# A change to a kernel

A Trainium2 kernel in raw Bass. Each change is traced through the code before it is run; then its result is given, and at the end why.

## The inputs

The reference program's inputs, by name, type and shape:

~~~text
x: float32 [8, 256, 256]
ctx_768: float32 [8, 77, 192]
L0_xattn_Wq: float32 [256, 256]
L0_xattn_bq: float32 [256]
L0_xattn_Wk: float32 [192, 256]
L0_xattn_bk: float32 [256]
L0_xattn_Wv: float32 [192, 256]
L0_xattn_bv: float32 [256]
L0_xattn_Wo: float32 [256, 256]
L0_xattn_bo: float32 [256]
L0_ffn_router_w: float32 [256, 8]
L0_ffn_router_b: float32 [8]
L0_ffn_expert_w: float32 [8, 256, 256]
L0_ffn_expert_b: float32 [8, 256]
~~~

## The kernel

This version passes the check below. Parts that the changes do not touch are left out, as marked.

~~~python
from contextlib import ExitStack
import numpy as np
import concourse.bass as bass
from concourse import mybir
ALU = mybir.AluOpType
ACT = mybir.ActivationFunctionType
F32 = mybir.dt.float32
BF16 = mybir.dt.bfloat16
AX_X = mybir.AxisListType.X
P = 128
TWO_BF16_ONES = float(np.array([0x3F803F80], np.uint32).view(np.float32)[0])
def xattn_moe_kernel(nc, x, ctx_in, wq, bq, wk, bk, wv, bv, wo, bo, router_w, router_b, expert_w, expert_b, out):
    B, SQ, DM = x.shape
    _, SK, DC = ctx_in.shape
    NE = router_w.shape[1]
    HEADS = 16
    DH = DM // HEADS
    C = DM // P
    HC = P // DH
    T = SQ // P
    NT = B * T
    CC = 2
    DCC = DC // CC
    U = HEADS // 2
    HB = B // 2
    EPS = 1e-5
    QBLK, KBLK = (0, 0, 0, 1, 1, 2), (0, 1, 2, 0, 1, 0)
    NBLK = len(QBLK)
    QRING = 4
    SCALE = DH ** -0.5
    assert DM == 256 and SQ == 256 and T == 2 and C == 2 and B % 2 == 0
    x_v = x.rearrange("b (p i) d -> b p i d", i=T)
    out_v = out.rearrange("b (p i) d -> b p i d", i=T)
    q_dram = nc.dram_tensor("q_parts", (B, 3, DM, SQ), BF16, kind="Internal").ap()
    k_dram = nc.dram_tensor("k_parts", (3, DM, B * SK), BF16, kind="Internal").ap()
    with ExitStack() as ctx:
        def sb(name, shape, dt=F32):
            return ctx.enter_context(nc.sbuf_tensor(name, shape, dt))
        def sem(name):
            return ctx.enter_context(nc.semaphore(name))
        NBANK = 4
        bank = [ctx.enter_context(nc.psum_tensor(f"bank{i}", [P, 512], F32)) for i in range(NBANK)]
        s_ps = [ctx.enter_context(nc.psum_tensor(f"s_ps{i}", [P, 512], F32)) for i in range(2)]
        pv_ps = [ctx.enter_context(nc.psum_tensor(f"pv_ps{i}", [P, 512], F32)) for i in range(2)]
        ident = sb("ident", [P, P])
        identb = sb("identb", [P, P], BF16)
        iota_e = sb("iota_e", [P, NE])
        minus_half = sb("minus_half", [P, T])
        wq_sb = sb("wq_sb", [P, C, DM])
        wk_sb = sb("wk_sb", [DCC, CC, DM])
        wv_sb = sb("wv_sb", [DCC, CC, DM])
        wo_sb = sb("wo_sb", [P, C, DM])
        wr_sb = sb("wr_sb", [P, C, NE])
        we_sb = sb("we_sb", [P, C, NE, DM])
# ... lines 55 to 61 left out
        be_sb = sb("be_sb", [P, NE, DM])
        ctx_sb = sb("ctx_sb", [SK, B, DC])
        ctxT = sb("ctxT", [DCC, CC, B * SK])
        KROWS = NBLK * DH + 2
        kT = sb("kT", [P, C, B * SK])
        kr = sb("kr", [P, C, B * SK])
        kpart = sb("kpart", [P, 3, C, B * SK], BF16)
        kst = sb("kst", [KROWS, HEADS, B * SK], BF16)
        q32 = sb("q32", [P, C, SQ])
        qr = sb("qr", [P, C, SQ])
# ... lines 72 to 74 left out
        x_sb = sb("x_sb", [P, B, T, DM])
# ... lines 76 to 88 left out
        stats2 = sb("stats2", [P, B, T, 6])
        mv2 = sb("mv2", [P, B, T, 2])
        rstd2 = sb("rstd2", [P, B, T])
        xn2 = sb("xn2", [P, T, DM])
        xn2T = sb("xn2T", [P, C, B * SQ])
        lg = sb("lg", [P, NT, NE])
        lgm = sb("lgm", [P, NT, NE])
        elg = sb("elg", [P, NT, NE])
        lmx = sb("lmx", [P, NT])
        idx = sb("idx", [P, NT])
        cand = sb("cand", [P, NT, NE])
        gate = sb("gate", [P, NT])
        ohg = sb("ohg", [P, NT, NE])
        names = ("zeroed ident sel vaug_z vaug_set kst_ones probs_z wq wk wv bcol ctx wo bo router we be bqs bvb "
                 "ctxT ctxT_sb kT kT_sb kh kr km kl kwr krd xT xT_sb q q_sb qh qr qm ql nmrow "
                 "v v_sb bn1 ag1 var1 rstd1 xn1 bvo bo2 xbias mx smax nmh nml nm nm_sb "
                 "scores exp pv pv_sb oT rec onorm aT aT_sb wo_ps x2 bn2 ag2 var2 rstd2 xn2 x2T x2T_sb "
                 "lg_ps lg rt elg ffn acc out").split()
        S = {n: sem("s_" + n) for n in names}
        s_qwr = [sem(f"s_qwr{i}") for i in range(2)]
        s_qrd = [sem(f"s_qrd{i}") for i in range(QRING)]
        s_xload = [sem(f"s_xload{b}") for b in range(B)]
        FRONT, MAXI, BACK = 3, 1, -1
        STEPS = range(-FRONT, B + 2)
        def valid(b):
            return 0 <= b < B
        def jobs_at(step, u):
            m, f, k = step + MAXI, step + FRONT, step + BACK
            plan = {
                0: [("x2T", k - 1, 0), ("mx", m, 0), ("mx", m, 1), ("mx", m, 2)],
                1: [("mx", m, 3), ("mx", m, 4)],
                2: [("oT", k, 0), ("oT", k, 1), ("lg", k - 1, 0)],
                3: [("mx", m, 5), ("mx", m, 6), ("mx", m, 7)],
                4: [("aT", k, 0), ("v", f, 0)],
                5: [("nm", m, 0), ("wo", k, 0)],
                6: [("xT", f, 0)] + ([("bvo", step + 2, 0)] if step == -2 else []),
                7: [("q", f, 0)],
            }[u]
            return [j for j in plan if valid(j[1])]
        order = [j for step in STEPS for u in range(U) for j in jobs_at(step, u)]
        bank_of = {j: bank[n % NBANK] for n, j in enumerate(order)}
        before = {j: (order[n - NBANK] if n >= NBANK else None) for n, j in enumerate(order)}
        def freed_by(job):
            kind, b, k = job
            return {"mx": (S["smax"], 8 * b + k + 1), "nm": (S["nm_sb"], b + 1), "wo": (S["x2"], b + 1),
                    "x2T": (S["x2T_sb"], b + 1), "lg": (S["lg"], b + 1), "oT": (S["onorm"], T * b + k + 1),
                    "aT": (S["aT_sb"], b + 1), "xT": (S["xT_sb"], b + 1), "q": (S["q_sb"], C * (b + 1)),
                    "v": (S["v_sb"], b + 1), "bvo": (S["bo2"], 1)}[kind]
        block = ctx.enter_context(nc.Block())
        @block.sync
        def _(sp):
            sp.dma_start(x_sb[:, 0], x_v[0]).then_inc(s_xload[0], 16)
            sp.dma_start(wq_sb[:], wq.rearrange("(c p) n -> p c n", p=P)).then_inc(S["wq"], 16)
            for b in range(1, 4):
                sp.dma_start(x_sb[:, b], x_v[b]).then_inc(s_xload[b], 16)
            sp.dma_start(wo_sb[:], wo.rearrange("(c p) n -> p c n", p=P)).then_inc(S["wo"], 16)
            sp.dma_start(bo_sb[:], bo.unsqueeze(0).broadcast_to([P, DM])).then_inc(S["bo"], 16)
            sp.wait_ge(S["kl"], 1)
            sp.dma_start(k_dram.rearrange("t (c p) k -> p t c k", p=P), kpart[:]).then_inc(S["kwr"], 16)
            sp.wait_ge(S["kwr"], 16)
            for i, part in enumerate(KBLK):
                sp.dma_start(kst[i * DH:(i + 1) * DH],
                             k_dram[part].rearrange("(h d) k -> d h k", d=DH)).then_inc(S["krd"], 16)
            for b in range(4, B):
                sp.dma_start(x_sb[:, b], x_v[b]).then_inc(s_xload[b], 16)
            for step in STEPS:
                m, f = step + MAXI, step + FRONT
                if valid(m):
                    sp.wait_ge(S["nm_sb"], m + 1)
                    if m >= QRING:
                        sp.wait_ge(S["scores"], U * (m - QRING + 1))
                    for a in range(2):
                        sp.dma_start(qst[NBLK * DH + a:NBLK * DH + a + 1, m % QRING],
                                     nmaxT[a * HEADS:(a + 1) * HEADS, :]).then_inc(S["nmrow"], 16)
                if valid(f):
                    sp.wait_ge(S["ql"], f + 1)
                    sp.dma_start(q_dram[f].rearrange("t (c p) s -> p t c s", p=P), qpart[:, f % 2]).then_inc(s_qwr[f % 2], 16)
                    if f >= QRING:
                        sp.wait_ge(S["scores"], U * (f - QRING + 1))
                    sp.wait_ge(s_qwr[f % 2], 16 * (f // 2 + 1))
                    for i, part in enumerate(QBLK):
                        sp.dma_start(qst[i * DH:(i + 1) * DH, f % QRING],
                                     q_dram[f, part].rearrange("(h d) s -> d h s", d=DH)).then_inc(s_qrd[f % QRING], 16)
                if step == 0:
                    for c in range(C):
                        sp.dma_start(we_sb[:, c], expert_w[:, c * P:(c + 1) * P, :].rearrange("e p n -> p e n")).then_inc(S["we"], 16)
                    sp.dma_start(be_sb[:].rearrange("p e n -> p (e n)"),
                                 expert_b.rearrange("e n -> (e n)").unsqueeze(0).broadcast_to([P, NE * DM])).then_inc(S["be"], 16)
            for b in range(B):
                sp.wait_ge(S["acc"], 2 * NE * T * (b + 1))
                sp.dma_start(out_v[b], x_sb[:, b]).then_inc(S["out"], 16)
            sp.wait_ge(S["out"], 16 * B)
        @block.gpsimd
        def _(pool):
            g = nc.gpsimd
            g.memset(ident[:], 0.0).then_inc(S["zeroed"], 1)
            g.memset(identb[:], 0.0).then_inc(S["zeroed"], 1)
            g.memset(minus_half[:], -0.5).then_inc(S["zeroed"], 1)
            pool.wait_ge(S["zeroed"], 3)
            for m in (ident, identb):
                g.affine_select(out=m[:], in_=m[:], compare_op=ALU.not_equal, fill=1.0, base=0,
                                pattern=[[-1, P]], channel_multiplier=1).then_inc(S["ident"], 1)
            g.iota(iota_e[:], pattern=[[1, NE]], base=0, channel_multiplier=0,
                   allow_small_or_imprecise_dtypes=True).then_inc(S["ident"], 1)
            def norm1(b):
                pool.wait_ge(S["var1"], b + 1)
                g.tensor_tensor(rstd[:, b, :], mv[:, b, :, 1], minus_half[:], ALU.pow).then_inc(S["rstd1"], 1)
                pool.wait_ge(S["rstd1"], b + 1)
                if b >= 1:
                    pool.wait_ge(S["xT"], b)
                for i in range(T):
                    g.tensor_scalar(xn[:, i], x_sb[:, b, i], mv[:, b, i, 0:1], rstd[:, b, i:i + 1],
                                    ALU.add, ALU.mult).then_inc(S["xn1"], 1)
            norm1(0)
            g.memset(vaug[:], 0.0).then_inc(S["vaug_z"], 1)
            pool.wait_ge(S["vaug_z"], 1)
            g.memset(vaug[:, :, :, DH:DH + 1], 1.0).then_inc(S["vaug_set"], 1)
            for step in STEPS:
                k, f = step + BACK, step + FRONT
                if step >= 0 and valid(step):
                    pool.wait_ge(S["bo2"], 1)
                    pool.wait_ge(S["xn1"], T * (step + 1))
                    g.tensor_tensor(x_sb[:, step], x_sb[:, step], bo_sb[:].unsqueeze(1).broadcast_to([P, T, DM]),
                                    ALU.add).then_inc(S["xbias"], 1)
                if valid(k):
                    pool.wait_ge(S["var2"], k + 1)
                    g.tensor_tensor(rstd2[:, k, :], mv2[:, k, :, 1], minus_half[:], ALU.pow).then_inc(S["rstd2"], 1)
                    pool.wait_ge(S["rstd2"], k + 1)
                    if k >= 1:
                        pool.wait_ge(S["x2T"], k)
                    for i in range(T):
                        g.tensor_scalar(xn2[:, i], x_sb[:, k, i], mv2[:, k, i, 0:1], rstd2[:, k, i:i + 1],
                                        ALU.add, ALU.mult).then_inc(S["xn2"], 1)
                if valid(f):
                    pool.wait_ge(S["qm"], f + 1)
                    g.tensor_tensor(qpart[:, f % 2, 2], qr[:], qpart[:, f % 2, 1], ALU.subtract).then_inc(S["ql"], 1)
                if valid(f + 1):
                    norm1(f + 1)
        @block.scalar
        def _(act):
            a = nc.scalar
            act.dma_start(ctx_sb[:], ctx_in.rearrange("b s d -> s b d")).then_inc(S["ctx"], 16)
            act.dma_start(wk_sb[:], wk.rearrange("(c p) n -> p c n", p=DCC)).then_inc(S["wk"], 16)
            for bias, bias_sb in ((bk, bk_sb), (bq, bq_sb), (bv, bv_sb)):
                act.dma_start(bias_sb[:], bias.rearrange("(c p) -> p c", p=P),
                              allow_slow_non_contiguous=True).then_inc(S["bcol"], 16)
            act.dma_start(wv_sb[:], wv.rearrange("(c p) n -> p c n", p=DCC)).then_inc(S["wv"], 16)
            act.dma_start(wr_sb[:], router_w.rearrange("(c p) n -> p c n", p=P)).then_inc(S["router"], 16)
# ... lines 237 to 254 left out
            def take_xT(b):
                act.wait_ge(S["xT"], b + 1)
                if b >= 1:
                    act.wait_ge(S["q"], b)
                a.copy(xnT[:].rearrange("p c s -> p (c s)"), bank_of["xT", b, 0][:]).then_inc(S["xT_sb"], 1)
# ... lines 260 to 281 left out
            def take_pv(b, half):
                act.wait_ge(S["pv"], 4 * b + 2 * half + 2)
                if b >= 1:
                    act.wait_ge(S["oT"], T * b)
                a.copy(rawT[:, 2 * half:2 * half + 2, :].rearrange("p q s -> p (q s)"), pv_ps[half][:]).then_inc(S["pv_sb"], 1)
            def take_aT(b):
                act.wait_ge(S["aT"], b + 1)
                if b >= 1:
                    act.wait_ge(S["wo_ps"], b)
                a.copy(attnT[:].rearrange("p c s -> p (c s)"), bank_of["aT", b, 0][:]).then_inc(S["aT_sb"], 1)
            def take_x2T(b):
                act.wait_ge(S["x2T"], b + 1)
                a.copy(xn2T[:, :, b * SQ:(b + 1) * SQ],
                       bank_of["x2T", b, 0][:].rearrange("p (c s) -> p c s", c=C)).then_inc(S["x2T_sb"], 1)
            for step in STEPS:
                m, f, k = step + MAXI, step + FRONT, step + BACK
                for u in range(U):
                    if valid(step):
# ... lines 300 to 305 left out
                        a.activation(probs[0:SK, n % 4].rearrange("p r s -> p (r s)"), s_ps[n % 2][0:SK, :],
                                     ACT.Exp).then_inc(S["exp"], 1)
                    if u == 0 and valid(k):
                        take_pv(k, 1)
                    if u == 0 and valid(k - 1):
                        take_x2T(k - 1)
                    if u == 4:
                        if valid(step):
# ... lines 314 to 321 left out
                        take_xT(f)
                    if u == 7 and valid(f):
                        take_q(f)
            act.wait_ge(S["rt"], 2)
            a.activation(elg[:], lgm[:], ACT.Exp).then_inc(S["elg"], 1)
        @block.vector
        def _(dve):
            v = nc.vector
            def moments(b, stats_, mv_, n):
                for i in range(T):
                    v.bn_stats(stats_[:, b, i, :], x_sb[:, b, i, :]).then_inc(S["bn" + n], 1)
                for i in range(T):
                    dve.wait_ge(S["bn" + n], T * b + i + 1)
# ... lines 335 to 338 left out
            def first_moments(b):
                dve.wait_ge(s_xload[b], 16)
                moments(b, stats, mv, "1")
            def key_parts():
                dve.wait_ge(S["kh"], 1)
                v.tensor_tensor(kr[:], kT[:], kpart[:, 0], ALU.subtract).then_inc(S["kr"], 1)
                dve.wait_ge(S["kr"], 1)
                v.tensor_copy(kpart[:, 1], kr[:]).then_inc(S["km"], 1)
                dve.wait_ge(S["km"], 1)
                v.tensor_tensor(kpart[:, 2], kr[:], kpart[:, 1], ALU.subtract).then_inc(S["kl"], 1)
            def query_parts(b):
                dve.wait_ge(S["qh"], b + 1)
                if b >= 1:
                    dve.wait_ge(S["ql"], b)
                v.tensor_tensor(qr[:], q32[:], qpart[:, b % 2, 0], ALU.subtract).then_inc(S["qr"], 1)
                dve.wait_ge(S["qr"], b + 1)
                v.tensor_copy(qpart[:, b % 2, 1], qr[:]).then_inc(S["qm"], 1)
            def maxima(b, parts):
                for k in parts:
                    i, grp = k // 4, k % 4
                    dve.wait_ge(S["mx"], 8 * b + k + 1)
                    if b >= 1 and k == 0:
                        dve.wait_ge(S["nml"], b)
                    v.tensor_reduce(smax[:, i, 4 * grp:4 * grp + 4],
                                    bank_of["mx", b, k][:, 0:4 * SK].rearrange("p (h k) -> p h k", k=SK),
                                    AX_X, ALU.max).then_inc(S["smax"], 1)
# ... lines 365 to 385 left out
            def residual(b):
                dve.wait_ge(S["wo_ps"], b + 1)
                dve.wait_ge(S["xbias"], b + 1)
                v.tensor_tensor(x_sb[:, b], bank_of["wo", b, 0][:].rearrange("p (i d) -> p i d", i=T),
                                x_sb[:, b], ALU.add).then_inc(S["x2"], 1)
                dve.wait_ge(S["x2"], b + 1)
                moments(b, stats2, mv2, "2")
            def logits(b):
                dve.wait_ge(S["lg_ps"], b + 1)
                v.tensor_tensor(lg[:, T * b:T * b + T],
                                bank_of["lg", b, 0][:, 0:T * NE].rearrange("p (i e) -> p i e", i=T),
                                br_sb[:].unsqueeze(1).broadcast_to([P, T, NE]), ALU.add).then_inc(S["lg"], 1)
            first_moments(0)
            v.memset(probs[64:P], 0.0).then_inc(S["probs_z"], 1)
            v.memset(kst[NBLK * DH:KROWS].rearrange("p h k -> p (h k)").bitcast(F32), TWO_BF16_ONES).then_inc(S["kst_ones"], 1)
            for step in STEPS:
                m, f, k = step + MAXI, step + FRONT, step + BACK
                if valid(m):
                    maxima(m, range(0, 5))
                if valid(k):
                    divide(k)
                if valid(k - 1):
                    if k == 1:
                        dve.wait_ge(S["router"], 32)
                    logits(k - 1)
                if valid(m):
                    maxima(m, range(5, 8))
                    neg_max(m)
                if valid(k):
                    residual(k)
                if f == 0:
                    key_parts()
                if valid(f):
                    query_parts(f)
                if valid(f + 1):
                    first_moments(f + 1)
                if step == -2:
                    dve.wait_ge(S["bvo"], 1)
                    dve.wait_ge(S["bo"], 16)
                    v.tensor_tensor(bo_sb[:], bank_of["bvo", 0, 0][:, 0:DM], bo_sb[:], ALU.add).then_inc(S["bo2"], 1)
            dve.wait_ge(S["lg"], B)
            dve.wait_ge(S["ident"], 3)
            v.tensor_reduce(lmx[:], lg[:], AX_X, ALU.max).then_inc(S["rt"], 1)
            dve.wait_ge(S["rt"], 1)
            v.tensor_tensor(lgm[:], lg[:], lmx[:].unsqueeze(2).broadcast_to([P, NT, NE]), ALU.subtract).then_inc(S["rt"], 1)
            dve.wait_ge(S["rt"], 2)
            v.tensor_scalar(cand[:], lgm[:], 0.0, float(NE), ALU.is_lt, ALU.mult).then_inc(S["rt"], 1)
            dve.wait_ge(S["rt"], 3)
            v.tensor_tensor(cand[:], cand[:], iota_e[:].unsqueeze(1).broadcast_to([P, NT, NE]), ALU.add).then_inc(S["rt"], 1)
            dve.wait_ge(S["rt"], 4)
            v.tensor_reduce(idx[:], cand[:], AX_X, ALU.min).then_inc(S["rt"], 1)
            dve.wait_ge(S["rt"], 5)
            v.tensor_tensor(ohg[:], cand[:], idx[:].unsqueeze(2).broadcast_to([P, NT, NE]), ALU.is_equal).then_inc(S["rt"], 1)
            dve.wait_ge(S["elg"], 1)
            v.tensor_reduce(gate[:], elg[:], AX_X, ALU.add).then_inc(S["rt"], 1)
            dve.wait_ge(S["rt"], 7)
            v.reciprocal(gate[:], gate[:]).then_inc(S["rt"], 1)
            dve.wait_ge(S["rt"], 8)
            v.tensor_tensor(ohg[:], ohg[:], gate[:].unsqueeze(2).broadcast_to([P, NT, NE]), ALU.mult).then_inc(S["rt"], 1)
            dve.wait_ge(S["rt"], 9)
            dve.wait_ge(S["be"], 16)
            n = 0
            for t in range(NT):
                y = x_sb[:, t // T, t % T, :]
                for e in range(NE):
                    if n:
                        dve.wait_ge(S["acc"], n)
                    v.scalar_tensor_tensor(out=y, in0=be_sb[:, e, :], scalar=ohg[:, t, e:e + 1], in1=y,
                                           op0=ALU.mult, op1=ALU.add).then_inc(S["acc"], 1)
                    n += 1
                    g = (NE // 2) * t + e // 2
                    dve.wait_ge(S["ffn"], g + 1)
                    dve.wait_ge(S["acc"], n)
                    v.scalar_tensor_tensor(out=y, in0=bank[g % NBANK][:, (e % 2) * DM:(e % 2 + 1) * DM],
                                           scalar=ohg[:, t, e:e + 1], in1=y,
                                           op0=ALU.mult, op1=ALU.add).then_inc(S["acc"], 1)
                    n += 1
        @block.tensor
        def _(pe):
# ... lines 465 to 486 left out
            def job(j):
# ... lines 488 to 548 left out
                elif kind == "x2T":
                    pe.wait_ge(S["xn2"], T * (b + 1))
                    for c in range(C):
                        for i in range(T):
                            last = transpose(dst[:, c * SQ + i * P:c * SQ + (i + 1) * P],
                                             xn2[:, i, c * P:(c + 1) * P], ident[:])
                    last.then_inc(S["x2T"], 1)
                else:
                    pe.wait_ge(S["x2T_sb"], b + 1)
                    for i in range(T):
                        for c in range(C):
                            last = m_(dst[:, i * NE:(i + 1) * NE], xn2T[:, c, b * SQ + i * P:b * SQ + (i + 1) * P],
                                      wr_sb[:, c, :], start=(c == 0), stop=(c == C - 1))
                    last.then_inc(S["lg_ps"], 1)
            def scores(b, u):
                n = U * b + u
                if n >= 2:
                    pe.wait_ge(S["exp"], n - 1)
                if u == 0:
                    pe.wait_ge(S["nmrow"], 32 * (b + 1))
                for r in range(2):
                    last = m_(s_ps[n % 2][0:SK, r * SQ:(r + 1) * SQ], kst[:, 2 * u + r, b * SK:(b + 1) * SK],
                              qst[:, b % QRING, 2 * u + r, :], start=True, stop=True)
                last.then_inc(S["scores"], 1)
            def weighted(g):
                b, q = g // 4, g % 4
                pe.wait_ge(S["exp"], 2 * g + 2)
                if g >= 4:
                    pe.wait_ge(S["pv_sb"], g // 2 - 1)
                for j in range(4):
                    last = m_(pv_ps[q // 2][32 * j:32 * j + 32, (q % 2) * SQ:(q % 2 + 1) * SQ], vaug[:, b, 4 * q + j, :],
                              probs[:, (2 * g + j // 2) % 4, j % 2, :], start=True, stop=True)
                last.then_inc(S["pv"], 1)
            for step in STEPS:
                if step == -MAXI:
                    pe.wait_ge(S["krd"], 16 * NBLK)
                if step == 0:
                    pe.wait_ge(S["kst_ones"], 1)
                    pe.wait_ge(S["router"], 32)
                for u in range(U):
                    if valid(step):
# ... lines 590 to 592 left out
                        weighted(g)
                    for j in jobs_at(step, u):
                        job(j)
            pe.wait_ge(S["we"], 16 * C)
            for n in range(1, NBANK + 1):
                pe.wait_ge(*freed_by(order[-n]))
            for t in range(NT):
                for e2 in range(NE // 2):
                    g = (NE // 2) * t + e2
                    if g >= NBANK:
                        pe.wait_ge(S["acc"], 4 * (g - NBANK) + 4)
                    for c in range(C):
                        last = m_(bank[g % NBANK][:], xn2T[:, c, t * P:(t + 1) * P],
                                  we_sb[:, c, 2 * e2:2 * e2 + 2, :].rearrange("p e n -> p (e n)"),
                                  start=(c == 0), stop=(c == C - 1))
                    last.then_inc(S["ffn"], 1)
_INS = ['x', 'ctx_768', 'L0_xattn_Wq', 'L0_xattn_bq', 'L0_xattn_Wk', 'L0_xattn_bk', 'L0_xattn_Wv', 'L0_xattn_bv',
        'L0_xattn_Wo', 'L0_xattn_bo', 'L0_ffn_router_w', 'L0_ffn_router_b', 'L0_ffn_expert_w', 'L0_ffn_expert_b']
_OUTS = [((8, 256, 256), 'float32')]
def kernel(**inputs):
# ... lines 613 to 618 left out
    for name in _INS:
        a = _np.ascontiguousarray(inputs[name])
        arrays[f"in_{name}_dram"] = a
        args.append(nc.dram_tensor(f"in_{name}_dram", a.shape, _mybir.dt.from_np(a.dtype), kind="ExternalInput").ap())
    for i, (shape, dtype) in enumerate(_OUTS):
        dt = _mybir.dt.from_np(_np.dtype(dtype))
        args.append(nc.dram_tensor(f"out_{i}_dram", shape, dt, kind="ExternalOutput").ap())
# ... lines 626 to 630 left out
~~~

## The check

Each version is built for the chip and then run in the instruction-level simulator with its race detector on. The run must end, and the outputs must be finite and agree with the reference within bounds. A version can fail by a data race, a semaphore race, a deadlock, NaN or inf, wrong values, a read of memory that it has not written, or a refusal by the build. The simulator fills memory that was never written with NaN and refuses most reads of bytes that still belong to an earlier tile.

## Change 1, to the kernel above

~~~diff
--- before.py
+++ after.py
@@ -6,6 +6,8 @@
 ACT = mybir.ActivationFunctionType
 F32 = mybir.dt.float32
 BF16 = mybir.dt.bfloat16
+I32 = mybir.dt.int32
+U32 = mybir.dt.uint32
 AX_X = mybir.AxisListType.X
 P = 128
 TWO_BF16_ONES = float(np.array([0x3F803F80], np.uint32).view(np.float32)[0])
@@ -28,10 +30,16 @@
     NBLK = len(QBLK)
     QRING = 4
     SCALE = DH ** -0.5
+    RB = B - 2
+    RT = RB * T
+    ST = RT + NE - 1
+    XRING, YRING = 6, 4
     assert DM == 256 and SQ == 256 and T == 2 and C == 2 and B % 2 == 0
     x_v = x.rearrange("b (p i) d -> b p i d", i=T)
     out_v = out.rearrange("b (p i) d -> b p i d", i=T)
     q_dram = nc.dram_tensor("q_parts", (B, 3, DM, SQ), BF16, kind="Internal").ap()
+    sorted_x = nc.dram_tensor("sorted_x", (ST * P, DM), F32, kind="Internal").ap()
+    sorted_y = nc.dram_tensor("sorted_y", (ST * P, DM), F32, kind="Internal").ap()
     k_dram = nc.dram_tensor("k_parts", (3, DM, B * SK), BF16, kind="Internal").ap()
     with ExitStack() as ctx:
         def sb(name, shape, dt=F32):
@@ -46,6 +54,11 @@
         identb = sb("identb", [P, P], BF16)
         iota_e = sb("iota_e", [P, NE])
         minus_half = sb("minus_half", [P, T])
+        before_me = sb("before_me", [P, P], BF16)
+        all_ones = sb("all_ones", [P, P], BF16)
+        upto = sb("upto", [P, NE, NE])
+        iota_t = sb("iota_t", [P, ST])
+        iota_rows = sb("iota_rows", [P, RT])
         wq_sb = sb("wq_sb", [P, C, DM])
         wk_sb = sb("wk_sb", [DCC, CC, DM])
         wv_sb = sb("wv_sb", [DCC, CC, DM])
@@ -89,8 +102,8 @@
         stats2 = sb("stats2", [P, B, T, 6])
         mv2 = sb("mv2", [P, B, T, 2])
         rstd2 = sb("rstd2", [P, B, T])
-        xn2 = sb("xn2", [P, T, DM])
-        xn2T = sb("xn2T", [P, C, B * SQ])
+        xn2 = sb("xn2", [P, B, T, DM])
+        xn2T = sb("xn2T", [P, C, 2, SQ])
         lg = sb("lg", [P, NT, NE])
         lgm = sb("lgm", [P, NT, NE])
         elg = sb("elg", [P, NT, NE])
@@ -99,14 +112,34 @@
         cand = sb("cand", [P, NT, NE])
         gate = sb("gate", [P, NT])
         ohg = sb("ohg", [P, NT, NE])
+        oh = sb("oh", [P, RT + 1, NE], BF16)
+        over = sb("over", [P, NE, RT])
+        tiles_of = sb("tiles_of", [P, NE])
+        prefix = sb("prefix", [P, NE, NE])
+        end_tile = sb("end_tile", [P, NE])
+        start_tile = sb("start_tile", [P, NE])
+        row_e = sb("row_e", [P, RT, NE])
+        row_f = sb("row_f", [P, RT])
+        row = sb("row", [P, RT], I32)
+        past = sb("past", [1, ST, NE])
+        exp_f = sb("exp_f", [1, ST])
+        exp_of = sb("exp_of", [1, ST], I32)
+        zeros = kr[:, 0, 0:DM]
+        xs = [kpart[:].rearrange("p t c k -> p (t c k)").bitcast(F32)[:, n * DM:(n + 1) * DM] for n in range(XRING)]
+        ys = [kT[:].rearrange("p c k -> p (c k)")[:, n * DM:(n + 1) * DM] for n in range(YRING)]
+        xsT = [qr[:, n] for n in range(2)]
         names = ("zeroed ident sel vaug_z vaug_set kst_ones probs_z wq wk wv bcol ctx wo bo router we be bqs bvb "
                  "ctxT ctxT_sb kT kT_sb kh kr km kl kwr krd xT xT_sb q q_sb qh qr qm ql nmrow "
                  "v v_sb bn1 ag1 var1 rstd1 xn1 bvo bo2 xbias mx smax nmh nml nm nm_sb "
                  "scores exp pv pv_sb oT rec onorm aT aT_sb wo_ps x2 bn2 ag2 var2 rstd2 xn2 x2T x2T_sb "
-                 "lg_ps lg rt elg ffn acc out").split()
+                 "lg_ps lg rt elg ffn acc out "
+                 "sort_c oh_z zeros zfill rank sortd st exp_of scattered xsT xsT_sb y y_sb gated comb").split()
         S = {n: sem("s_" + n) for n in names}
         s_qwr = [sem(f"s_qwr{i}") for i in range(2)]
         s_qrd = [sem(f"s_qrd{i}") for i in range(QRING)]
+        s_xs = [sem(f"s_xs{i}") for i in range(XRING)]
+        s_ys = [sem(f"s_ys{i}") for i in range(YRING)]
+        s_back = [sem(f"s_back{b}") for b in range(RB)]
         s_xload = [sem(f"s_xload{b}") for b in range(B)]
         FRONT, MAXI, BACK = 3, 1, -1
         STEPS = range(-FRONT, B + 2)
@@ -115,16 +148,23 @@
         def jobs_at(step, u):
             m, f, k = step + MAXI, step + FRONT, step + BACK
             plan = {
-                0: [("x2T", k - 1, 0), ("mx", m, 0), ("mx", m, 1), ("mx", m, 2)],
+                0: [("x2T", k - 1, 0)] * (step < B) + [("mx", m, 0), ("mx", m, 1), ("mx", m, 2)],
                 1: [("mx", m, 3), ("mx", m, 4)],
-                2: [("oT", k, 0), ("oT", k, 1), ("lg", k - 1, 0)],
+                2: [("oT", k, 0), ("oT", k, 1)] + [("lg", k - 1, 0)] * (step < B),
                 3: [("mx", m, 5), ("mx", m, 6), ("mx", m, 7)],
-                4: [("aT", k, 0), ("v", f, 0)],
+                4: [("aT", k, 0), ("v", f, 0)] + [("rank", 0, 0)] * (step == RB + 1),
                 5: [("nm", m, 0), ("wo", k, 0)],
                 6: [("xT", f, 0)] + ([("bvo", step + 2, 0)] if step == -2 else []),
                 7: [("q", f, 0)],
             }[u]
+            plan = plan + {(B, 7): [("x2T", B - 2, 0)], (B + 1, 0): [("lg", B - 2, 0)], (B + 1, 1): [("x2T", B - 1, 0)],
+                     (B + 1, 3): [("lg", B - 1, 0)]}.get((step, u), [])
             return [j for j in plan if valid(j[1])]
+        def sorted_at(step, u):
+            if step < B:
+                return range(0)
+            first = {B: (0, 0, 0, 0, 1, 2, 4, 6, 9), B + 1: (9, 11, 13, 15, 17, ST, ST, ST, ST)}[step]
+            return range(first[u], first[u + 1])
         order = [j for step in STEPS for u in range(U) for j in jobs_at(step, u)]
         bank_of = {j: bank[n % NBANK] for n, j in enumerate(order)}
         before = {j: (order[n - NBANK] if n >= NBANK else None) for n, j in enumerate(order)}
@@ -133,7 +173,8 @@
             return {"mx": (S["smax"], 8 * b + k + 1), "nm": (S["nm_sb"], b + 1), "wo": (S["x2"], b + 1),
                     "x2T": (S["x2T_sb"], b + 1), "lg": (S["lg"], b + 1), "oT": (S["onorm"], T * b + k + 1),
                     "aT": (S["aT_sb"], b + 1), "xT": (S["xT_sb"], b + 1), "q": (S["q_sb"], C * (b + 1)),
-                    "v": (S["v_sb"], b + 1), "bvo": (S["bo2"], 1)}[kind]
+                    "v": (S["v_sb"], b + 1), "rank": (S["sortd"], 5),
+                    "bvo": (S["bo2"], 1)}[kind]
         block = ctx.enter_context(nc.Block())
         @block.sync
         def _(sp):
@@ -174,8 +215,25 @@
                         sp.dma_start(we_sb[:, c], expert_w[:, c * P:(c + 1) * P, :].rearrange("e p n -> p e n")).then_inc(S["we"], 16)
                     sp.dma_start(be_sb[:].rearrange("p e n -> p (e n)"),
                                  expert_b.rearrange("e n -> (e n)").unsqueeze(0).broadcast_to([P, NE * DM])).then_inc(S["be"], 16)
+                if step == 2:
+                    sp.wait_ge(S["zeros"], 1)
+                    sp.dma_start(sorted_x.rearrange("(t p) d -> p t d", p=P),
+                                 zeros.unsqueeze(1).broadcast_to([P, ST, DM])).then_inc(S["zfill"], 16)
+            sp.wait_ge(S["scattered"], 16 * RT)
+            for n in range(ST + XRING - 1):
+                if n < ST:
+                    if n >= XRING:
+                        sp.wait_ge(S["xsT"], n - XRING + 1)
+                    sp.dma_start(xs[n % XRING], sorted_x[n * P:(n + 1) * P, :]).then_inc(s_xs[n % XRING], 16)
+                m = n - XRING + 1
+                if m >= 0:
+                    sp.wait_ge(S["y_sb"], m + 1)
+                    sp.dma_start(sorted_y[m * P:(m + 1) * P, :], ys[m % YRING]).then_inc(s_ys[m % YRING], 16)
             for b in range(B):
-                sp.wait_ge(S["acc"], 2 * NE * T * (b + 1))
+                if b < RB:
+                    sp.wait_ge(S["comb"], b + 1)
+                else:
+                    sp.wait_ge(S["acc"], 2 * NE * T * (b - RB + 1))
                 sp.dma_start(out_v[b], x_sb[:, b]).then_inc(S["out"], 16)
             sp.wait_ge(S["out"], 16 * B)
         @block.gpsimd
@@ -190,6 +248,19 @@
                                 pattern=[[-1, P]], channel_multiplier=1).then_inc(S["ident"], 1)
             g.iota(iota_e[:], pattern=[[1, NE]], base=0, channel_multiplier=0,
                    allow_small_or_imprecise_dtypes=True).then_inc(S["ident"], 1)
+            g.memset(before_me[:], 1.0).then_inc(S["sort_c"], 1)
+            g.memset(all_ones[:], 1.0).then_inc(S["sort_c"], 1)
+            g.memset(upto[:], 1.0).then_inc(S["sort_c"], 1)
+            g.memset(oh[:], 0.0).then_inc(S["oh_z"], 1)
+            g.iota(iota_t[:], pattern=[[1, ST]], base=0, channel_multiplier=0,
+                   allow_small_or_imprecise_dtypes=True).then_inc(S["sort_c"], 1)
+            g.iota(iota_rows[:], pattern=[[P, RT]], base=0, channel_multiplier=0,
+                   allow_small_or_imprecise_dtypes=True).then_inc(S["sort_c"], 1)
+            pool.wait_ge(S["sort_c"], 5)
+            g.affine_select(out=before_me[:], in_=before_me[:], compare_op=ALU.is_gt, fill=0.0, base=0,
+                            pattern=[[1, P]], channel_multiplier=-1).then_inc(S["sort_c"], 1)
+            g.affine_select(out=upto[:], in_=upto[:], compare_op=ALU.is_ge, fill=0.0, base=0,
+                            pattern=[[1, NE], [-1, NE]], channel_multiplier=0).then_inc(S["sort_c"], 1)
             def norm1(b):
                 pool.wait_ge(S["var1"], b + 1)
                 g.tensor_tensor(rstd[:, b, :], mv[:, b, :, 1], minus_half[:], ALU.pow).then_inc(S["rstd1"], 1)
@@ -210,20 +281,34 @@
                     pool.wait_ge(S["xn1"], T * (step + 1))
                     g.tensor_tensor(x_sb[:, step], x_sb[:, step], bo_sb[:].unsqueeze(1).broadcast_to([P, T, DM]),
                                     ALU.add).then_inc(S["xbias"], 1)
+                if step == RB + 1:
+                    pool.wait_ge(S["sortd"], 7)
+                    pool.wait_ge(S["zfill"], 16)
+                    pool.wait_ge(S["xn2"], RT)
+                    for t in range(RT):
+                        g.indirect_dma_start(sorted_x[:, :], bass.IndirectOffsetOnAxis(ap=row[:, t:t + 1].bitcast(U32), axis=0),
+                                             xn2[:, t // T, t % T], None).then_inc(S["scattered"], 16)
                 if valid(k):
                     pool.wait_ge(S["var2"], k + 1)
                     g.tensor_tensor(rstd2[:, k, :], mv2[:, k, :, 1], minus_half[:], ALU.pow).then_inc(S["rstd2"], 1)
                     pool.wait_ge(S["rstd2"], k + 1)
-                    if k >= 1:
-                        pool.wait_ge(S["x2T"], k)
                     for i in range(T):
-                        g.tensor_scalar(xn2[:, i], x_sb[:, k, i], mv2[:, k, i, 0:1], rstd2[:, k, i:i + 1],
+                        g.tensor_scalar(xn2[:, k, i], x_sb[:, k, i], mv2[:, k, i, 0:1], rstd2[:, k, i:i + 1],
                                         ALU.add, ALU.mult).then_inc(S["xn2"], 1)
                 if valid(f):
                     pool.wait_ge(S["qm"], f + 1)
                     g.tensor_tensor(qpart[:, f % 2, 2], qr[:], qpart[:, f % 2, 1], ALU.subtract).then_inc(S["ql"], 1)
                 if valid(f + 1):
                     norm1(f + 1)
+            for n in range(YRING):
+                pool.wait_ge(s_ys[n], 16 * len(range(n, ST, YRING)))
+            pool.wait_ge(S["scattered"], 16 * RT)
+            for t in range(RT):
+                g.indirect_dma_start(xn2[:, t // T, t % T], None, sorted_y[:, :],
+                                     bass.IndirectOffsetOnAxis(ap=row[:, t:t + 1].bitcast(U32), axis=0)).then_inc(s_back[t // T], 16)
+            for b in range(RB):
+                pool.wait_ge(S["gated"], T * (b + 1))
+                g.tensor_tensor(x_sb[:, b], x_sb[:, b], xn2[:, b], ALU.add).then_inc(S["comb"], 1)
         @block.scalar
         def _(act):
             a = nc.scalar
@@ -291,8 +376,18 @@
                 a.copy(attnT[:].rearrange("p c s -> p (c s)"), bank_of["aT", b, 0][:]).then_inc(S["aT_sb"], 1)
             def take_x2T(b):
                 act.wait_ge(S["x2T"], b + 1)
-                a.copy(xn2T[:, :, b * SQ:(b + 1) * SQ],
+                if b >= 2:
+                    act.wait_ge(S["lg_ps"], b - 1)
+                a.copy(xn2T[:, :, b % 2, :],
                        bank_of["x2T", b, 0][:].rearrange("p (c s) -> p c s", c=C)).then_inc(S["x2T_sb"], 1)
+            def take_xsT(n):
+                act.wait_ge(S["xsT"], n + 1)
+                if n >= 2:
+                    act.wait_ge(S["y"], n - 1)
+                a.copy(xsT[n % 2], s_ps[0][:, (n % 2) * DM:(n % 2 + 1) * DM]).then_inc(S["xsT_sb"], 1)
+            def exp_logits(t0, t1):
+                act.wait_ge(S["rt"], 2 if t0 == 0 else 11)
+                a.activation(elg[:, t0:t1], lgm[:, t0:t1], ACT.Exp).then_inc(S["elg"], 1)
             for step in STEPS:
                 m, f, k = step + MAXI, step + FRONT, step + BACK
                 for u in range(U):
@@ -307,7 +402,7 @@
                                      ACT.Exp).then_inc(S["exp"], 1)
                     if u == 0 and valid(k):
                         take_pv(k, 1)
-                    if u == 0 and valid(k - 1):
+                    if u == 0 and valid(k - 1) and step < B:
                         take_x2T(k - 1)
                     if u == 4:
                         if valid(step):
@@ -322,8 +417,22 @@
                         take_xT(f)
                     if u == 7 and valid(f):
                         take_q(f)
-            act.wait_ge(S["rt"], 2)
-            a.activation(elg[:], lgm[:], ACT.Exp).then_inc(S["elg"], 1)
+                    if step == RB + 1 and u == 6:
+                        exp_logits(0, RT)
+                    if (step, u) == (B, 7):
+                        take_x2T(B - 2)
+                    if (step, u) == (B + 1, 1):
+                        take_x2T(B - 1)
+                    for n in sorted_at(step, u):
+                        if n == 0:
+                            take_xsT(0)
+                        if n + 1 < ST:
+                            take_xsT(n + 1)
+            exp_logits(RT, NT)
+            act.wait_ge(S["rt"], 9)
+            for t in range(RT):
+                act.wait_ge(s_back[t // T], 16 * T)
+                a.mul(xn2[:, t // T, t % T], xn2[:, t // T, t % T], gate[:, t:t + 1]).then_inc(S["gated"], 1)
         @block.vector
         def _(dve):
             v = nc.vector
@@ -395,6 +504,67 @@
                 v.tensor_tensor(lg[:, T * b:T * b + T],
                                 bank_of["lg", b, 0][:, 0:T * NE].rearrange("p (i e) -> p i e", i=T),
                                 br_sb[:].unsqueeze(1).broadcast_to([P, T, NE]), ALU.add).then_inc(S["lg"], 1)
+            def route(t0, t1, r):
+                n = t1 - t0
+                v.tensor_reduce(lmx[:, t0:t1], lg[:, t0:t1], AX_X, ALU.max).then_inc(S["rt"], 1)
+                dve.wait_ge(S["rt"], r + 1)
+                v.tensor_tensor(lgm[:, t0:t1], lg[:, t0:t1], lmx[:, t0:t1].unsqueeze(2).broadcast_to([P, n, NE]),
+                                ALU.subtract).then_inc(S["rt"], 1)
+                dve.wait_ge(S["rt"], r + 2)
+                v.tensor_scalar(cand[:, t0:t1], lgm[:, t0:t1], 0.0, float(NE), ALU.is_lt, ALU.mult).then_inc(S["rt"], 1)
+                dve.wait_ge(S["rt"], r + 3)
+                v.tensor_tensor(cand[:, t0:t1], cand[:, t0:t1], iota_e[:].unsqueeze(1).broadcast_to([P, n, NE]),
+                                ALU.add).then_inc(S["rt"], 1)
+                dve.wait_ge(S["rt"], r + 4)
+                v.tensor_reduce(idx[:, t0:t1], cand[:, t0:t1], AX_X, ALU.min).then_inc(S["rt"], 1)
+                dve.wait_ge(S["rt"], r + 5)
+                v.tensor_tensor(ohg[:, t0:t1], cand[:, t0:t1], idx[:, t0:t1].unsqueeze(2).broadcast_to([P, n, NE]),
+                                ALU.is_equal).then_inc(S["rt"], 1)
+                dve.wait_ge(S["rt"], r + 6)
+            def gates(t0, t1, r):
+                dve.wait_ge(S["elg"], 1 if t0 == 0 else 2)
+                v.tensor_reduce(gate[:, t0:t1], elg[:, t0:t1], AX_X, ALU.add).then_inc(S["rt"], 1)
+                dve.wait_ge(S["rt"], r + 7 + (t0 == 0))
+                v.reciprocal(gate[:, t0:t1], gate[:, t0:t1]).then_inc(S["rt"], 1)
+            def sort():
+                dve.wait_ge(S["oh_z"], 1)
+                dve.wait_ge(S["sort_c"], 7)
+                v.tensor_copy(oh[:, 0:RT], ohg[:, 0:RT]).then_inc(S["rt"], 1)
+                dve.wait_ge(S["rank"], 1)
+                rank = bank_of["rank", 0, 0][:, 0:(RT + 1) * NE].rearrange("p (t e) -> p t e", e=NE)
+                v.tensor_tensor(over[:], rank[:, RT].unsqueeze(2).broadcast_to([P, NE, RT]),
+                                iota_rows[:].unsqueeze(1).broadcast_to([P, NE, RT]), ALU.is_gt).then_inc(S["sortd"], 1)
+                dve.wait_ge(S["sortd"], 1)
+                v.tensor_reduce(tiles_of[:], over[:], AX_X, ALU.add).then_inc(S["sortd"], 1)
+                dve.wait_ge(S["sortd"], 2)
+                v.tensor_tensor(prefix[:], tiles_of[:].unsqueeze(1).broadcast_to([P, NE, NE]), upto[:],
+                                ALU.mult).then_inc(S["sortd"], 1)
+                dve.wait_ge(S["sortd"], 3)
+                v.tensor_reduce(end_tile[:], prefix[:], AX_X, ALU.add).then_inc(S["sortd"], 1)
+                dve.wait_ge(S["sortd"], 4)
+                v.tensor_tensor(start_tile[:], end_tile[:], tiles_of[:], ALU.subtract).then_inc(S["st"], 1)
+                dve.wait_ge(S["st"], 1)
+                v.scalar_tensor_tensor(out=row_e[:], in0=start_tile[:].unsqueeze(1).broadcast_to([P, RT, NE]),
+                                       scalar=float(P), in1=rank[:, 0:RT], op0=ALU.mult, op1=ALU.add).then_inc(S["sortd"], 1)
+                dve.wait_ge(S["sortd"], 5)
+                v.tensor_tensor(row_e[:], row_e[:], ohg[:, 0:RT], ALU.mult).then_inc(S["st"], 1)
+                dve.wait_ge(S["st"], 2)
+                v.tensor_reduce(row_f[:], row_e[:], AX_X, ALU.add).then_inc(S["sortd"], 1)
+                dve.wait_ge(S["sortd"], 6)
+                v.tensor_copy(row[:], row_f[:]).then_inc(S["sortd"], 1)
+                v.tensor_tensor(past[:], iota_t[0:1].unsqueeze(2).broadcast_to([1, ST, NE]),
+                                end_tile[0:1].unsqueeze(1).broadcast_to([1, ST, NE]), ALU.is_ge).then_inc(S["st"], 1)
+                dve.wait_ge(S["st"], 3)
+                v.tensor_reduce(exp_f[:], past[:], AX_X, ALU.add).then_inc(S["st"], 1)
+                dve.wait_ge(S["st"], 4)
+                v.tensor_scalar(exp_of[:], exp_f[:], float(NE - 1), None, ALU.min).then_inc(S["exp_of"], 1)
+            def take_y(n):
+                e = v.value_load(exp_of[0:1, n:n + 1], min_val=0, max_val=NE - 1)
+                if n >= YRING:
+                    dve.wait_ge(s_ys[n % YRING], 16 * (n // YRING))
+                dve.wait_ge(S["y"], n + 1)
+                v.tensor_tensor(ys[n % YRING].unsqueeze(1), s_ps[1][:, (n % 2) * DM:(n % 2 + 1) * DM].unsqueeze(1),
+                                be_sb[:, bass.ds(e, 1), :], ALU.add).then_inc(S["y_sb"], 1)
             first_moments(0)
             v.memset(probs[64:P], 0.0).then_inc(S["probs_z"], 1)
             v.memset(kst[NBLK * DH:KROWS].rearrange("p h k -> p (h k)").bitcast(F32), TWO_BF16_ONES).then_inc(S["kst_ones"], 1)
@@ -404,17 +574,42 @@
                     maxima(m, range(0, 5))
                 if valid(k):
                     divide(k)
-                if valid(k - 1):
+                if valid(k - 1) and step < B:
                     if k == 1:
                         dve.wait_ge(S["router"], 32)
                     logits(k - 1)
                 if valid(m):
                     maxima(m, range(5, 8))
                     neg_max(m)
+                if step == RB + 1:
+                    route(0, RT, 0)
+                    sort()
+                if step == B:
+                    dve.wait_ge(S["be"], 16)
+                    dve.wait_ge(S["exp_of"], 1)
+                    for u in range(6):
+                        for n in sorted_at(step, u):
+                            take_y(n)
                 if valid(k):
                     residual(k)
+                if step == RB + 1:
+                    gates(0, RT, 0)
+                if step == B:
+                    for u in range(6, U):
+                        for n in sorted_at(step, u):
+                            take_y(n)
+                if step == B + 1:
+                    for u in range(U):
+                        if u == 0:
+                            logits(B - 2)
+                        if u == 3:
+                            logits(B - 1)
+                        for n in sorted_at(step, u):
+                            take_y(n)
                 if f == 0:
                     key_parts()
+                    dve.wait_ge(S["kl"], 1)
+                    v.memset(zeros, 0.0).then_inc(S["zeros"], 1)
                 if valid(f):
                     query_parts(f)
                 if valid(f + 1):
@@ -423,29 +618,14 @@
                     dve.wait_ge(S["bvo"], 1)
                     dve.wait_ge(S["bo"], 16)
                     v.tensor_tensor(bo_sb[:], bank_of["bvo", 0, 0][:, 0:DM], bo_sb[:], ALU.add).then_inc(S["bo2"], 1)
-            dve.wait_ge(S["lg"], B)
-            dve.wait_ge(S["ident"], 3)
-            v.tensor_reduce(lmx[:], lg[:], AX_X, ALU.max).then_inc(S["rt"], 1)
-            dve.wait_ge(S["rt"], 1)
-            v.tensor_tensor(lgm[:], lg[:], lmx[:].unsqueeze(2).broadcast_to([P, NT, NE]), ALU.subtract).then_inc(S["rt"], 1)
-            dve.wait_ge(S["rt"], 2)
-            v.tensor_scalar(cand[:], lgm[:], 0.0, float(NE), ALU.is_lt, ALU.mult).then_inc(S["rt"], 1)
-            dve.wait_ge(S["rt"], 3)
-            v.tensor_tensor(cand[:], cand[:], iota_e[:].unsqueeze(1).broadcast_to([P, NT, NE]), ALU.add).then_inc(S["rt"], 1)
-            dve.wait_ge(S["rt"], 4)
-            v.tensor_reduce(idx[:], cand[:], AX_X, ALU.min).then_inc(S["rt"], 1)
-            dve.wait_ge(S["rt"], 5)
-            v.tensor_tensor(ohg[:], cand[:], idx[:].unsqueeze(2).broadcast_to([P, NT, NE]), ALU.is_equal).then_inc(S["rt"], 1)
-            dve.wait_ge(S["elg"], 1)
-            v.tensor_reduce(gate[:], elg[:], AX_X, ALU.add).then_inc(S["rt"], 1)
-            dve.wait_ge(S["rt"], 7)
-            v.reciprocal(gate[:], gate[:]).then_inc(S["rt"], 1)
-            dve.wait_ge(S["rt"], 8)
-            v.tensor_tensor(ohg[:], ohg[:], gate[:].unsqueeze(2).broadcast_to([P, NT, NE]), ALU.mult).then_inc(S["rt"], 1)
-            dve.wait_ge(S["rt"], 9)
-            dve.wait_ge(S["be"], 16)
+            route(RT, NT, 9)
+            gates(RT, NT, 9)
+            dve.wait_ge(S["rt"], 18)
+            v.tensor_tensor(ohg[:, RT:NT], ohg[:, RT:NT], gate[:, RT:NT].unsqueeze(2).broadcast_to([P, NT - RT, NE]),
+                            ALU.mult).then_inc(S["rt"], 1)
+            dve.wait_ge(S["rt"], 19)
             n = 0
-            for t in range(NT):
+            for t in range(RT, NT):
                 y = x_sb[:, t // T, t % T, :]
                 for e in range(NE):
                     if n:
@@ -453,7 +633,7 @@
                     v.scalar_tensor_tensor(out=y, in0=be_sb[:, e, :], scalar=ohg[:, t, e:e + 1], in1=y,
                                            op0=ALU.mult, op1=ALU.add).then_inc(S["acc"], 1)
                     n += 1
-                    g = (NE // 2) * t + e // 2
+                    g = (NE // 2) * (t - RT) + e // 2
                     dve.wait_ge(S["ffn"], g + 1)
                     dve.wait_ge(S["acc"], n)
                     v.scalar_tensor_tensor(out=y, in0=bank[g % NBANK][:, (e % 2) * DM:(e % 2 + 1) * DM],
@@ -551,13 +731,20 @@
                     for c in range(C):
                         for i in range(T):
                             last = transpose(dst[:, c * SQ + i * P:c * SQ + (i + 1) * P],
-                                             xn2[:, i, c * P:(c + 1) * P], ident[:])
+                                             xn2[:, b, i, c * P:(c + 1) * P], ident[:])
                     last.then_inc(S["x2T"], 1)
+                elif kind == "rank":
+                    pe.wait_ge(S["rt"], 7)
+                    m_(dst[:, 0:(RT + 1) * NE], before_me[:], oh[:].rearrange("p t e -> p (t e)"), start=True, stop=False)
+                    for t in range(RT):
+                        last = m_(dst[:, (t + 1) * NE:(RT + 1) * NE], all_ones[:],
+                                  oh[:, t].unsqueeze(1).broadcast_to([P, RT - t, NE]), start=False, stop=(t == RT - 1))
+                    last.then_inc(S["rank"], 1)
                 else:
                     pe.wait_ge(S["x2T_sb"], b + 1)
                     for i in range(T):
                         for c in range(C):
-                            last = m_(dst[:, i * NE:(i + 1) * NE], xn2T[:, c, b * SQ + i * P:b * SQ + (i + 1) * P],
+                            last = m_(dst[:, i * NE:(i + 1) * NE], xn2T[:, c, b % 2, i * P:(i + 1) * P],
                                       wr_sb[:, c, :], start=(c == 0), stop=(c == C - 1))
                     last.then_inc(S["lg_ps"], 1)
             def scores(b, u):
@@ -579,6 +766,23 @@
                     last = m_(pv_ps[q // 2][32 * j:32 * j + 32, (q % 2) * SQ:(q % 2 + 1) * SQ], vaug[:, b, 4 * q + j, :],
                               probs[:, (2 * g + j // 2) % 4, j % 2, :], start=True, stop=True)
                 last.then_inc(S["pv"], 1)
+            def turn(n):
+                pe.wait_ge(s_xs[n % XRING], 16 * (n // XRING + 1))
+                if n >= 2:
+                    pe.wait_ge(S["xsT_sb"], n - 1)
+                for c in range(C):
+                    last = transpose(s_ps[0][:, (n % 2) * DM + c * P:(n % 2) * DM + (c + 1) * P],
+                                     xs[n % XRING][:, c * P:(c + 1) * P], ident[:])
+                last.then_inc(S["xsT"], 1)
+            def expert(n):
+                e = nc.tensor.value_load(exp_of[0:1, n:n + 1], min_val=0, max_val=NE - 1)
+                pe.wait_ge(S["xsT_sb"], n + 1)
+                if n >= 2:
+                    pe.wait_ge(S["y_sb"], n - 1)
+                for c in range(C):
+                    last = m_(s_ps[1][:, (n % 2) * DM:(n % 2 + 1) * DM], xsT[n % 2][:, c * P:(c + 1) * P],
+                              we_sb[:, c, bass.ds(e, 1), :], start=(c == 0), stop=(c == C - 1))
+                last.then_inc(S["y"], 1)
             for step in STEPS:
                 if step == -MAXI:
                     pe.wait_ge(S["krd"], 16 * NBLK)
@@ -593,16 +797,23 @@
                         weighted(g)
                     for j in jobs_at(step, u):
                         job(j)
-            pe.wait_ge(S["we"], 16 * C)
+                    for n in sorted_at(step, u):
+                        if n == 0:
+                            pe.wait_ge(S["we"], 16 * C)
+                            pe.wait_ge(S["exp_of"], 1)
+                            turn(0)
+                        if n + 1 < ST:
+                            turn(n + 1)
+                        expert(n)
             for n in range(1, NBANK + 1):
                 pe.wait_ge(*freed_by(order[-n]))
-            for t in range(NT):
+            for t in range(RT, NT):
                 for e2 in range(NE // 2):
-                    g = (NE // 2) * t + e2
+                    g = (NE // 2) * (t - RT) + e2
                     if g >= NBANK:
                         pe.wait_ge(S["acc"], 4 * (g - NBANK) + 4)
                     for c in range(C):
-                        last = m_(bank[g % NBANK][:], xn2T[:, c, t * P:(t + 1) * P],
+                        last = m_(bank[g % NBANK][:], xn2T[:, c, t // T % 2, t % T * P:(t % T + 1) * P],
                                   we_sb[:, c, 2 * e2:2 * e2 + 2, :].rearrange("p e n -> p (e n)"),
                                   start=(c == 0), stop=(c == C - 1))
                     last.then_inc(S["ffn"], 1)
~~~

### Trace

1. The diff in order.
- Constants: RB, RT, ST, XRING=6, YRING=4. DRAM `sorted_x` and `sorted_y`.
- SBUF: sort constants and sort tiles. `xn2` gains a B axis, and `xn2T` shrinks to two slots. `zeros`, `xs`, `ys` and `xsT` alias `kr`, `kpart`, `kT` and `qr`.
- Semaphores: `sort_c` to `comb`, `s_xs`, `s_ys`, `s_back`.
- Jobs: `x2T`/`lg` of the last two batches move, `rank` is added, and `sorted_at` is added.
- SP: zero fill, sorted loads and stores, and new output waits.
- Pool: constants, scatters at step RB+1, gathers, and the final add.
- ACT: `take_xsT`, a split exp, and gate multiplies.
- DVE: `route`, `gates`, `sort`, `take_y`. The old routing tail is removed with its waits on `lg`, `ident`, `rt`, `elg` and `be`.
- PE: `rank`, `turn`, `expert`, and a shortened dense tail.

2. Numbers. B=8, T=2, so RB=6, RT=12, NT=16, ST=11+NE. STEPS runs from -3 to 9. The split work starts at step 7 (RB+1).

3. Aliases. `kpart` holds 3·2·(8·SK) bf16, and with SK=77 that is 7392 bytes a partition, room for six slots of 1024. `kT` holds 1232 fp32, room for four slots of 256. The first `xs` load follows SP's own waits on `kl` and `kwr`. The `kr` memset follows `dve.wait_ge(S["kl"], 1)`. `qr` is last used for batch 7 at step 4, while `xsT` starts at step 8. The sizes fit at SK=77, which `ctx_768` fixes.

4. Does `turn(0)` overwrite `s_ps[0]` before exp has read it? `sorted_at(8, 3)` is range(0,1), so turns 0 and 1 issue at step 8, u=3. The last `pv` half is taken at step 8, u=0, and `weighted` waits on `exp` up to 64. Part of the call site is left out, but `oT` of batch 7 at u=2 needs that data, which places the exps earlier.

5. Sort rings. Load n=6 waits `xsT` ≥ 1. Store 0 is issued at n=5 after `y_sb` ≥ 1. `take_y(4)` waits `s_ys[0]` ≥ 16, given by store 0. `take_y(8)` waits 32, given by store 4 at n=9, whose load needs `xsT` ≥ 4. Each slot has its own semaphore, as the Trainium skill asks under "DMA: Bandwidth & Descriptors". No cycle shows here.

6. Bank order for `rank`. At step 7 the jobs are x2T5, oT6.0, oT6.1, lg5, aT6, rank, wo6. `rank` reuses the bank of oT6.0, freed by `onorm`. aT7 later reuses the bank of `rank` and waits `sortd` ≥ 5, which is incremented by the `row_e` instruction, the last reader of `rank`. Accumulation opens with `start=True` over all 13·NE columns, and the later matmuls stay inside them. This holds.

7. Scatter and gather. Pool waits `sortd` 7, `zfill` 16 and `xn2` 12 before scattering; SP waits 16·12 before loading. The rows are unique by rank. Pool waits every `s_ys` total and `scattered` before the gathers. `s_back[b]` is waited for at its full 32. Closed.

8. Removed waits: `dve.wait_ge(S["lg"], B)` and `dve.wait_ge(S["ident"], 3)` stood before the first read of `lg` and of `iota_e`. What replaces the first? DVE at step 7 runs as follows. m=8 is invalid, so `maxima` is skipped. k=6, so `divide(6)` runs. k-1=5 and step<8, so `logits(5)` runs, whose last line writes `lg[:, 10:12]` and increments `lg` to 6. The next `valid(m)` block is skipped. Then `route(0, RT, 0)` starts with `v.tensor_reduce(lmx[:, t0:t1], lg[:, t0:t1], ...)`, reading `lg[:, 0:12]`.

9. Does any wait stand between those two instructions? `route` waits only after its first instruction, for `rt` ≥ 1. `logits` waits for `lg_ps` before its write, and DVE does not wait on `lg` afterwards. `divide(6)` lies before the write, so its hidden lines cannot help. The write and the read of `lg[:, 10:12]` are adjacent on DVE with no semaphore.

10. Is the DVE queue enough? The Trainium skill, in "VectorE: DVE Perf Modes", states that the DRAIN does not make a same-engine read-after-write safe; the tail of a just-written tile was measured stale, and a semaphore removes this. The kernel itself waits for DVE's own increments, as in `dve.wait_ge(S["x2"], b + 1)` before `moments`. The pair in step 9 is therefore an unordered read after write, on every schedule.

11. The `ident` wait: `iota_e` comes from Pool at the start, and the `cand` add reads it in `route` before `sort` waits on `sort_c`. DVE has by then passed waits on much later Pool increments, so this one is weak and secondary.

12. Counting `rt`. `route(0, RT, 0)`: 1 to 6. The `oh` copy: 7. `gates`: reduce 8, wait 0+7+1=8, reciprocal 9. ACT's wait for 9 fits. `route(RT, NT, 9)`: lmx 10, lgm 11 (matches ACT's 11), cand 12 and 13, idx 14, ohg 15. `gates`: reduce 16, wait 9+7+0=16, reciprocal 17.

13. The next line is `dve.wait_ge(S["rt"], 18)`. Can anything reach 18? The only further increment is the `ohg` multiply behind that same wait. There is no second `sort()` copy. DVE stops there for ever; `acc` never rises, and SP waits for `acc` before storing batch 6. This is a certain hang, but only at the kernel's tail.

14. Second `lg` read. `route(RT, NT, 9)` follows `logits(7)` with several `take_y` between them. It also lacks an own wait on `lg`. It adds nothing to the ranking.

15. Space: `xn2` grows by 14 KiB and `xn2T` shrinks by 12 KiB. Left-out tiles prevent a total. `ys` and `be_sb` are SBUF and `s_ps[1]` is the single PSUM input, so `take_y` is legal.

16. Weighing. Two faults are certain: the `lg` read after write in step 7 with no wait, and the unreachable `rt` value 18 after step 9. The race is met first, when `route(0, RT, 0)` starts, well before DVE reaches the tail. The forecast is a data race on `lg` between `logits(5)` and the first reduction of `route`; should the detector let same-engine order stand, the run would hang on `rt` ≥ 18.

Verdict before the run: it fails with a data race (chance of passing: 3 in 100).

### Result

The version failed with a data race.

~~~text
RaceCondition: Single-core race (core 0)
READ(lg) without proper synchronization with prior op WRITE(lg) which is DVE instruction #227, but this READ is only synchronized with DVE instructions through #225.
Prior Instruction I-1503 : DVE TensorTensor wait:S[s_lg_ps]>=6 out=[dt.float32@lg_set+80:[[128, 128], [1, 16]]] in=[dt.float32@bank2_set:[[512, 128], [1, 16]], dt.float32@br_sb_set:[[8, 128], [0, 2], [1, 8]]] op=AluOpType.add  update:S[s_lg]++1
Current Instruction I-1504 : DVE TensorReduce out=[dt.float32@lmx_set:[[16, 128], [1, 12]]] in=[dt.float32@lg_set:[[128, 128], [8, 12], [1, 8]]] op=AluOpType.max axis=AxisListType.X  update:S[s_rt]++1
~~~

## Trying a fix

Step 9 found it: instruction I-1503 is `logits(5)` raising `lg` to 6, and I-1504 is the `lmx` reduction in `route(0, RT, 0)`. `route` must wait for `lg` at `t1 // T`. Steps 11 and 13 name the missing `ident` wait and the unreachable 18.

~~~diff
--- before.py
+++ after.py
@@ -507,4 +507,6 @@
             def route(t0, t1, r):
                 n = t1 - t0
+                dve.wait_ge(S["lg"], t1 // T)
+                dve.wait_ge(S["ident"], 3)
                 v.tensor_reduce(lmx[:, t0:t1], lg[:, t0:t1], AX_X, ALU.max).then_inc(S["rt"], 1)
                 dve.wait_ge(S["rt"], r + 1)
@@ -621,8 +623,8 @@
             route(RT, NT, 9)
             gates(RT, NT, 9)
-            dve.wait_ge(S["rt"], 18)
+            dve.wait_ge(S["rt"], 17)
             v.tensor_tensor(ohg[:, RT:NT], ohg[:, RT:NT], gate[:, RT:NT].unsqueeze(2).broadcast_to([P, NT - RT, NE]),
                             ALU.mult).then_inc(S["rt"], 1)
-            dve.wait_ge(S["rt"], 19)
+            dve.wait_ge(S["rt"], 18)
             n = 0
             for t in range(RT, NT):
~~~

The new wait asks for `lg` 6 in the first `route` call and 8 in the second, both already issued on DVE, and `ident` reaches 3 early. The second reciprocal makes `rt` 17 and the `ohg` multiply 18, so the tail can proceed. No memory is added. Ring and bank counts close; indirect transfers and left-out lines remain the main risk. Chance of passing: 82 in 100.

The patched version failed with a data race.

~~~text
PsumBankConflict: PSUM bank conflict (core 0): Activation READ(s_ps0) and the earlier PE WRITE(s_ps0) both use PSUM bank 4, partitions 0-31, and nothing orders them: the earlier instruction is PE instruction #819 and engine Activation is only synchronized with PE instructions through #817. Two engines may not access one 2048-byte PSUM bank within the same 32-partition quadrant at the same time, reads included and whether or not their bytes overlap (here partitions 0-127 on PE and 0-127 on Activation): the bank is one single-ported RAM per partition and the hardware does not arbitrate. On trn2 the NEFF runs to completion and NRT reports TRAINIUM_NC_ERROR_TYPE_PSUM_COLLISION (NRT_EXEC_COMPLETED_WITH_ERR, code 1004), a colliding read can return corrupted data and a colliding Activation or DVE write is mostly dropped; measured for every pairing of a PE write, an Activation read or write and a DVE read or write in one block, clean across quadrants and across banks. Order the two with a semaphore wait, or put them on different banks. (neuron-cc's scheduler fences such pairs, in a pass conc
~~~

### A second try, on top of the first

The first try's `lg` cause is gone; the run now shows a fault it hid. Change 1 puts both halves of the turn ring in `s_ps[0]`. `turn(n)` and `turn(n + 1)` each make `C` = 2 transposes. ACT in `take_xsT(n)` waits for `xsT` n + 1, which fits its sync through PE #817, while the write #819 fits the last transpose of `turn(n + 1)`. That turn waits only for `xsT_sb` n, the take before. The columns differ, the bank does not. `expert` and `take_y` repeat the slip in `s_ps[1]`. Each slot needs its own bank, which keeps the overlap: `s_ps[n % 2]` for turns, `pv_ps[n % 2]` for experts. The existing n - 1 waits then order each bank's reuse; `pv_sb` at `2 * B` guards the handover of `pv_ps`.

~~~diff
--- before.py
+++ after.py
@@ -385,5 +385,5 @@
                 if n >= 2:
                     act.wait_ge(S["y"], n - 1)
-                a.copy(xsT[n % 2], s_ps[0][:, (n % 2) * DM:(n % 2 + 1) * DM]).then_inc(S["xsT_sb"], 1)
+                a.copy(xsT[n % 2], s_ps[n % 2][:, 0:DM]).then_inc(S["xsT_sb"], 1)
             def exp_logits(t0, t1):
                 act.wait_ge(S["rt"], 2 if t0 == 0 else 11)
@@ -566,5 +566,5 @@
                     dve.wait_ge(s_ys[n % YRING], 16 * (n // YRING))
                 dve.wait_ge(S["y"], n + 1)
-                v.tensor_tensor(ys[n % YRING].unsqueeze(1), s_ps[1][:, (n % 2) * DM:(n % 2 + 1) * DM].unsqueeze(1),
+                v.tensor_tensor(ys[n % YRING].unsqueeze(1), pv_ps[n % 2][:, 0:DM].unsqueeze(1),
                                 be_sb[:, bass.ds(e, 1), :], ALU.add).then_inc(S["y_sb"], 1)
             first_moments(0)
@@ -774,5 +774,5 @@
                     pe.wait_ge(S["xsT_sb"], n - 1)
                 for c in range(C):
-                    last = transpose(s_ps[0][:, (n % 2) * DM + c * P:(n % 2) * DM + (c + 1) * P],
+                    last = transpose(s_ps[n % 2][:, c * P:(c + 1) * P],
                                      xs[n % XRING][:, c * P:(c + 1) * P], ident[:])
                 last.then_inc(S["xsT"], 1)
@@ -783,5 +783,5 @@
                     pe.wait_ge(S["y_sb"], n - 1)
                 for c in range(C):
-                    last = m_(s_ps[1][:, (n % 2) * DM:(n % 2 + 1) * DM], xsT[n % 2][:, c * P:(c + 1) * P],
+                    last = m_(pv_ps[n % 2][:, 0:DM], xsT[n % 2][:, c * P:(c + 1) * P],
                               we_sb[:, c, bass.ds(e, 1), :], start=(c == 0), stop=(c == C - 1))
                 last.then_inc(S["y"], 1)
@@ -804,4 +804,5 @@
                             pe.wait_ge(S["we"], 16 * C)
                             pe.wait_ge(S["exp_of"], 1)
+                            pe.wait_ge(S["pv_sb"], 2 * B)
                             turn(0)
                         if n + 1 < ST:
~~~

Slots n and n + 1 now lie in different banks, and slot n + 2 waits for the copy or add that frees its bank. ACT takes the last `pv` half at step 8, u = 0, so the new wait for 16 is met before turn 0 at u = 3. No space is added. A later fault in the indirect transfers or the output tail may still be hidden. Chance of passing: 80 in 100.

The patched version passed the check.

The run confirms both patches together: the `lg` race and the bank conflict are gone and the run ends, though it was not run on a chip. They cure the faults and give up no ring overlap. The `ident` and `pv_sb` waits were not tested alone. The count of 16 for `pv_sb` rests partly on the call of `take_pv(b, 0)`, which lies in left-out lines. "Ring and bank counts close" was false for the banks. "That turn waits only for `xsT_sb` n" is false: `turn` also waits on `s_xs`, and `turn(1)` on no `xsT_sb`.

## Why change 1 failed

Two rules decide the case. A DVE instruction that reads what the DVE instruction before it wrote needs a wait that covers the writer, or an explicit drain, between the two; the first message and "VectorE: DVE Perf Modes" show that DVE's own order is not enough. The original had `dve.wait_ge(S["lg"], B)` before its single reduction.

Two engines may not be in one PSUM bank and the same 32-partition quadrant at once, whatever the columns; the second message gives it. The original used `s_ps[n % 2]` and `pv_ps[half]`, one bank for each slot.

A chip may be harmed by the first. The Trainium skill measured on trn2 that a `tensor_copy` of the tail of the tile just written by the same engine sees about 32 bf16 columns stale. Here the 16 fp32 columns written are the last that the reduction reads, after 80 others, so that measurement does not show whether they would be stale. Stale logits could misroute tokens; the effect in this kernel is not run. For the second fault, the message names a PSUM collision on trn2 and a read that can return corrupted data.

The trace in hindsight. The forecast was right. Steps 8 to 10 decided it and hold: the removed wait on `lg`, the adjacent write and read at step 7, and the skill page's rule.

Steps 12 and 13 found a second fault: `rt` ends at 17, so the wait for 18 cannot be met. The patched version waits for 17 and then 18, and its run ends; the hang itself was not run. The result settles the doubt in step 16: DVE's own order does not satisfy the checker for this read after write.

Steps 4 and 15 did not ask whether two engines meet in one bank. `turn(n + 1)` may write one half of `s_ps[0]` while `take_xsT(n)` reads the other, and the run after the first try failed on that. `expert(n + 1)` and `take_y(n)` shared `s_ps[1]` likewise; no run reported that pair. Step 4 leaned partly on a left-out call site.

To carry over. When a block at the kernel's end is turned into a helper called mid-loop, list the waits that stood before its first read. Check that each survives with the count for the new range, same-engine producers included, and recount every literal semaphore value behind it. Where a ring lies in PSUM and two engines may work on neighbouring slots at once in the same partition quadrant, give each slot its own bank, or order the two engines with a semaphore wait.
